# A change to a kernel

A Trainium2 kernel in raw Bass. Each change is traced through the code before it is run; then its result is given, and at the end why.

## The inputs

From the reference program:

~~~python
kernel_name = 'mk_macaron_d2_jaxref_r8_692c98'
~~~

The reference program's inputs, by name, type and shape:

~~~text
L0_attn_x: float32 [4, 1024, 128]
L0_attn_Wi: float32 [128, 128]
L0_attn_bi: float32 [128]
L0_attn_Wh: float32 [128, 128]
L0_attn_bh: float32 [128]
L0_ffn_w_up: float32 [512, 128]
L0_ffn_w_down: float32 [128, 512]
L1_attn_guidance_trajectories: float32 [64, 128]
L1_ffn_attn_mask: bool [512, 512]
L1_ffn_Wg: float32 [128, 16]
L1_ffn_Wq: float32 [16, 128, 64]
L1_ffn_bq: float32 [16, 64]
L1_ffn_Wkv: float32 [16, 128, 128]
L1_ffn_bkv: float32 [16, 128]
L1_ffn_Wo: float32 [16, 64, 128]
L1_ffn_bo: float32 [128]
L1_ffn_ln_g: float32 [128]
L1_ffn_ln_b: float32 [128]
~~~

## The kernel

This version passes the check below. Parts that the changes do not touch are left out, as marked.

~~~python
import math
from contextlib import ExitStack
import concourse.bass as bass
from concourse import mybir
fp32 = mybir.dt.float32
fp16 = mybir.dt.float16
bf16 = mybir.dt.bfloat16
ALU = mybir.AluOpType
ACT = mybir.ActivationFunctionType
P = 128
BATCH = 4
TIME = 1024
D = 128
FF = 512
BLOCKS = FF // P
STEPS = P // BATCH
TILES = TIME * BATCH // P
GUIDES = 64
WINDOW = 8
LN_EPS = 1e-5
RMS_EPS = 1e-8
MAG_EPS = 1e-6
WSUM_EPS = 1e-8
GUIDE = 0.4
HALF_MAX = 65504.0
LO = 2048.0
def build(nc, x, wup_t, wdown_t, wi_t, wh_t, b_i, b_h, guides, ln_g, ln_b, ident32, ident16, diag_mask,
          window_mats, window_eps, out):
    ctx = ExitStack()
    with ctx:
        def sb(name, shape, dt=fp32):
            return ctx.enter_context(nc.sbuf_tensor(name, shape, dt))
        def bank(name, dt=fp32):
            return ctx.enter_context(nc.psum_tensor(name, [P, 512], dt))
        def sem(name):
            return ctx.enter_context(nc.semaphore(name))
        X = sb("X", [P, TILES * D])
        up_w = sb("up_w", [P, FF], fp16)
        down_w = sb("down_w", [P, BLOCKS * D], fp16)
# ... lines 40 to 42 left out
        bias = sb("bias", [1, P])
# ... lines 44 to 59 left out
        w32 = sb("w32", [P, 2, FF])
        wtmp = sb("wtmp", [P, 2, FF])
        wsign = sb("wsign", [P, 2, FF])
        absum = sb("absum", [P, 2])
        warm = sb("warm", [P, 1])
        thr = sb("thr", [P, 2])
# ... lines 66 to 68 left out
        rbias1 = sb("rbias1", [1, 2, P])
# ... lines 70 to 81 left out
        F = {}
# ... lines 83 to 125 left out
        Z = [bank("Z0"), bank("Z1")]
        HF = bank("HF")
        U = [bank("U0"), bank("U1")]
        ZP = bank("ZP")
        DN = bank("DN")
        TA = bank("TA")
        T, A, T_pre = TA[:, 0:P], TA[:, 2 * P:2 * P + D + 1], DN[:, 0:P]
        S = {}
        for s in ("pre", "post"):
            for n in ("bn", "mv", "sd", "den", "scale", "xs", "xsT", "a_hi", "a_lo", "up0", "up1", "g0", "g1",
                      "ghi", "glo0", "glo1", "gram", "ss", "rms", "rden", "rs", "y"):
                S[s + n] = sem(s + "_" + n)
        for n in ("lnbn", "lnmv", "lnr", "xn", "xnT", "xnhi", "xnlo", "hT", "x2",
# ... lines 139 to 143 left out
                  "z", "h", "near", "zp", "guess", "hlo", "xi", "xi16", "stored",
                  "in_x0", "in_x1", "in_x", "in_up", "in_down", "ident", "in_mask", "in_r", "in_b1", "in_b", "in_g", "in_i16", "in_c", "in_ln",
                  "split", "stepT", "stepTs", "exT", "abs", "sign", "abs_down", "down", "vgate", "shifts", "ghi", "glo", "wcol", "thr_sum", "thr", "tern", "gprep", "gps", "gpe", "ones",
                  "pconst", "bsplit", "biased", "ones16", "lnready", "pads"):
            S[n] = sem(n)
# ... lines 149 to 151 left out
        def after(eng, name, n):
            if isinstance(n, int) and n <= 0:
                return
            eng.wait_ge(S[name], n)
        def tile_of(t):
            return X[:, bass.ds(t * D, D)]
        def stages(r, only=None):
            if only:
                return tuple(only == s for s in ("pre", "first", "traj", "last"))
            if isinstance(r, int):
                return (r + 1 < TILES, 0 <= r - 1 < TILES, 0 <= r - 2 < TILES, 0 <= r - 3 < TILES)
            return True, True, True, True
        def after_recurrence():
            third_last_end = {1: 1, 3: 6.1, 4: 9.1, 5: 9.15, 6: 9.2, 7: 9.3, 8: 44.6, 9: 44.7, 10: 44.8}
            second_last = {0: 1.1, 2: 2.05, 3: 2.1, 4: 3.1, 5: 6.05, 7: 1.2, 8: 7.5, 12: 8.5, 13: 8.6, 14: 12.5, 15: 18.5,
                           16: 18.6, 17: 18.7, 18: 25.1, 19: 25.2, 20: 31, 22: 34.2, 24: 36.1, 26: 36.2, 27: 40.5,
                           28: 41.3, 29: 43.5, 30: 44.5, 31: 55.2}
            second_last_end = {0: 41.45, 1: 55.5, 3: 57.1, 4: 59.2, 5: 61.6, 6: 59.35, 7: 59.5, 8: 59.6, 9: 68.5,
                               10: 68.6}
            final = {13: 41.1, 14: 41.2, 16: 43, 15: 43.6, 17: 46, 18: 55.1, 19: 41.4, 21: 49.5, 31: 59.1}
            final_end = {1: 59.25, 2: 59.3}
            placed = [(k, TILES, "first", k) for k in range(STEPS)]
            for k in range(STEPS):
                placed.append((third_last_end.get(k, k), TILES, "last", k))
                placed.append((second_last.get(k, k), TILES, "traj", k))
                placed.append((second_last_end.get(k, 60 + k), TILES + 1, "last", k))
                placed.append((final.get(k, k + (31 if k <= 10 else 29)), TILES + 1, "traj", k))
                placed.append((final_end.get(k, 60 + k), TILES + 2, "last", k))
            rank = {(TILES, "first"): 0, (TILES, "last"): 1, (TILES, "traj"): 2, (TILES + 1, "last"): 3,
                    (TILES + 1, "traj"): 4, (TILES + 2, "last"): 5}
            return [(r, stage, k) for _, r, stage, k in sorted(placed, key=lambda e: (e[0], rank[e[1], e[2]]))]
        def mixed(r):
            return DN[:, 0:P] if r == TILES else x2[1 - r % 2][:]
        def post_T(r):
            return ZP[:, 0:P] if isinstance(r, int) and r == TILES else T
        def down_bank(s, n):
            if s == "pre":
                return DN
            return Z[1] if isinstance(n, int) and n == TILES else U[0]
        def gram_bank(s, n):
            if s == "pre":
                return Z[1] if n == 1 else DN
            return DN if n == TILES else down_bank(s, n)
        def step_of(r):
            if isinstance(r, int) and r >= TILES:
                return (Z[0] if r == TILES else U[1])[:, 0:P]
            return diff[:]
        def is_last(r):
            return isinstance(r, int) and r == TILES + 1
        def scores(r, width, stage):
            if is_last(r):
                return (HF if stage == 1 else Z[1])[:, 0:width]
            return A[:, 0:width]
        def unit_bank(r):
            return DN[:, 0:P] if r == TILES + 1 else T
        def pre_count(r):
            return min(r + 2, TILES) if isinstance(r, int) else r + 2
        @block.sync
        def _(sp):
# ... lines 211 to 225 left out
            sp.dma_start(X[:, 0:D], x[0:P, :]).then_inc(S["in_x0"], 16)
            sp.dma_start(w32[:, 0, :], wup_t).then_inc(S["in_up"], 16)
            sp.dma_start(rbias1[:, 0, :], b_i).then_inc(S["in_b1"], 16)
            sp.dma_start(rbias1[:, 1, :], b_h).then_inc(S["in_b1"], 16)
            sp.dma_start(w32[:, 1, :].rearrange("p (b d) -> p b d", b=BLOCKS),
                         wdown_t.rearrange("(b p) d -> p b d", p=P)).then_inc(S["in_down"], 16)
# ... lines 232 to 247 left out
            def iteration(r, par):
                for k in range(STEPS):
                    moves(r, par, k)
# ... lines 251 to 256 left out
        def _(pool):
# ... lines 258 to 267 left out
            def bias_parts():
                pool.wait_ge(S["in_b"], 32)
                nc.gpsimd.tensor_tensor(bsum[:], rbias[:, 0, :], rbias[:, 1, :], ALU.add).then_inc(S["bsplit"], 1)
                pool.wait_ge(S["bsplit"], 1)
                nc.gpsimd.tensor_copy(bpart[:, 0, :], bsum[:]).then_inc(S["bsplit"], 1)
# ... lines 273 to 284 left out
                pool.wait_ge(S["bsplit"], 7)
                nc.gpsimd.tensor_tensor(bias_rows[:], bpart[:, 0, :], bpart[:, 1, :], ALU.add).then_inc(S["bsplit"], 1)
                pool.wait_ge(S["bsplit"], 9)
                nc.gpsimd.tensor_tensor(bias_rows[:], bias_rows[:], bpart[:, 2, :], ALU.add).then_inc(S["biased"], 1)
            def g_low(s, n, half):
                f = F[s]
                after(pool, s + f"g{half}", n)
                b = slice(2 * half, 2 * half + 2)
                nc.gpsimd.tensor_tensor(
                    f["g_parts"][:, b, 1, :], f["g"][:, half * 256:half * 256 + 256].rearrange("p (b c) -> p b c", b=2),
                    f["g_parts"][:, b, 0, :], ALU.subtract).then_inc(S[s + f"glo{half}"], 1)
            def root(dst, src, exponent, need, made, n):
                after(pool, need, n)
                nc.gpsimd.tensor_tensor(dst, src, exponent, ALU.pow).then_inc(S[made], 1)
            def fill(r, par, k, only=None):
                pre, first, traj, last = stages(r, only)
                n_pre, n_a, n_b, n_c = r + 2, r, r - 1, r - 2
                if r < 0 and k == 23:
                    root(F["pre"]["sd"][:], F["pre"]["mv"][:, :, 1], p_half[:], "premv", "presd", 4)
                if r == 0 and k == 3:
                    root(F["pre"]["sd"][:], F["pre"]["mv"][:, :, 1], p_half[:], "premv", "presd", 6)
                if r >= 0 and k == 21 and r + 3 < TILES:
                    root(F["pre"]["sd"][:], F["pre"]["mv"][:, :, 1], p_half[:], "premv", "presd", 2 * r + 8)
                if k == 1 and r < 0:
                    root(F["pre"]["sd"][:], F["pre"]["mv"][:, :, 1], p_half[:], "premv", "presd", 2 * n_pre)
                if k == 3 and first:
                    root(F["post"]["sd"][:], F["post"]["mv"][:, :, 1], p_half[:], "postmv", "postsd", 2 * n_a)
                if k == 4 and traj:
                    root(e_r[:], e_mv[:, 1:2], p_mhalf[:], "emv", "er", n_b)
                pc = 1 - par
                if k == 5 and last:
                    after(pool, "x5", n_c)
                    nc.gpsimd.tensor_tensor(N2[pc]["xb"][:], x5[pc][:], half_b[:], ALU.add).then_inc(S["n2xb"], 1)
                if k == 7 and last:
                    root(N2[pc]["r"][:], N2[pc]["mv"][:, 1:2], p_mhalf[:], "n2mv", "n2r", n_c)
                if k == 9 and pre and r >= 0:
                    g_low("pre", n_pre, 0)
                if k == 11 and pre and r >= 0:
                    g_low("pre", n_pre, 1)
                if k == 14 and traj and is_last(r):
                    root(irec[:], magc[:], p_mhalf[:], "magc", "irec", n_b)
# ... lines 326 to 334 left out
                if k == 17:
                    if pre:
                        root(F["pre"]["rms"][:], F["pre"]["ss"][:], p_half[:, 0:1], "press", "prerms", n_pre)
                if k == 18 and r == 0:
                    root(gscale[:], gmax2[:], p_half[:, 0:1], "gprep", "gps", 6)
                if k == 18 and first and r < TILES:
                    g_low("post", n_a, 1)
                if k == 22 and pre:
                    root(ln_r[:], ln_mv[:, 1:2], p_mhalf[:], "lnmv", "lnr", n_pre)
                if k == 22 and r == 0:
                    bias_parts()
# ... lines 346 to 357 left out
                if k == 29 - q and first:
                    if r == 1:
                        after(pool, "lnready", 2)
                    after(pool, "posty", n_a)
                    nc.gpsimd.tensor_tensor(N1["xb"][:], x3[:], half_b[:], ALU.add).then_inc(S["n1xb"], 1)
                if k == 30 - q and first:
                    root(N1["r"][:], N1["mv"][:, 1:2], p_mhalf[:], "n1mv", "n1r", n_a)
            def iteration(r, par):
                for k in range(STEPS):
                    fill(r, par, k)
# ... lines 368 to 372 left out
        def _(act):
            def step(r, par, k):
                cols = slice(BATCH * k, BATCH * k + BATCH)
                if not (r == 0 and k == 0):
                    act.wait_ge(z_ready, r * STEPS + k)
                nc.scalar.activation(HF[:, cols], Z[par][:, cols], ACT.Tanh).then_inc(h_ready, 1)
                nc.scalar.activation(h_near[par][:, cols], Z[par][:, cols], ACT.Tanh).then_inc(near_ready, 1)
            def foresee(r, par, k):
                cols = slice(BATCH * k, BATCH * k + BATCH)
                first = r == 0 and k == 0
                if first:
                    act.wait_ge(S["xi16"], 1)
                else:
                    act.wait_ge(zp_ready, r * STEPS + (k + 1))
                nc.scalar.activation(guess[par][:, cols], (Z[par] if first else ZP)[:, cols],
                                     ACT.Tanh).then_inc(guess_ready, 1)
            def high(dst, src, need, made, n, scale=1.0):
                after(act, need, n)
                nc.scalar.activation(dst, src, ACT.Copy, scale=scale).then_inc(S[made], 1)
            def gelu_high(s, n, half, told):
                after(act, s + f"up{half}", n)
                done = nc.scalar.activation(F[s]["g_parts"][:, 2 * half:2 * half + 2, 0, :],
                                            U[half][:, 0:256].rearrange("p (b c) -> p b c", b=2), ACT.Gelu)
                if told:
                    done.then_inc(S[s + "ghi"], 1)
            def gelu_full(s, n, half):
                nc.scalar.activation(F[s]["g"][:, half * 256:half * 256 + 256], U[half][:, 0:256],
                                     ACT.Gelu).then_inc(S[s + f"g{half}"], 1)
            def fill(r, par, k, only=None):
                pre, first, traj, last = stages(r, only)
                n_pre, n_a, n_b, n_c = r + 2, r, r - 1, r - 2
                if k == 0 and r == -1:
                    act.wait_ge(S["in_up"], 16)
                    nc.scalar.activation(wtmp[:, 0, :], w32[:, 0, :], ACT.Abs,
                                         accum_out=absum[:, 0:1]).then_inc(S["abs"], 1)
                    nc.scalar.activation(wsign[:, 0, :], w32[:, 0, :], ACT.Sign).then_inc(S["sign"], 1)
                    act.wait_ge(S["in_down"], 16)
                    nc.scalar.activation(wtmp[:, 1, :], w32[:, 1, :], ACT.Abs,
                                         accum_out=absum[:, 1:2]).then_inc(S["abs_down"], 1)
                if k == 3 and pre:
                    high(F["pre"]["a_hi"][:], T_pre, "prexsT", "prea_hi", n_pre)
                if k == 3 and r == -1:
                    nc.scalar.activation(wsign[:, 1, :], w32[:, 1, :], ACT.Sign).then_inc(S["sign"], 1)
                if k == 7 and pre:
                    gelu_high("pre", n_pre, 0, r == -1)
                if k == 8 and first:
                    high(F["post"]["a_hi"][:], post_T(r), "postxsT", "posta_hi", n_a)
                if k == 9 and first and r == TILES:
                    nc.scalar.activation(x2[1 - par][:], DN[:, 0:P], ACT.Copy).then_inc(S["x2"], 1)
                if k == 9 and pre:
                    gelu_full("pre", n_pre, 0)
                if k == 10 and pre:
                    gelu_high("pre", n_pre, 1, r == -1)
                if k == 11 and pre:
                    gelu_full("pre", n_pre, 1)
                if k == 12 and traj:
                    after(act, "diff", n_b)
                    nc.scalar.activation(sq_junk[:], step_of(r), ACT.Square, accum_out=mag2[:]).then_inc(S["mag2"], 1)
                if k == 14 and traj and is_last(r):
                    high(step_T[:], Z[0][:, 0:P], "stepT", "stepTs", 1)
                if k == 13 and first:
                    gelu_high("post", n_a, 0, r == TILES)
                if k == 14 and first:
                    gelu_full("post", n_a, 0)
                if k == (21 if is_last(r) else 15) and traj:
                    after(act, "mag", n_b)
                    nc.scalar.activation(mw[par][:], mag[:], ACT.Tanh, scale=2.0).then_inc(S["mw"], 1)
                if k == 16 and first:
                    gelu_high("post", n_a, 1, r == TILES)
                if k == 17 and traj and not is_last(r):
                    high(u_hi[:], unit_bank(r), "unitT", "uhi", n_b)
                if k == 28 and traj and is_last(r):
                    high(gate_hi[:], v[par][:, D:D + 1], "vgate", "ghi", n_b, 1.0 / LO)
                if k == 18 and first:
                    gelu_full("post", n_a, 1)
# ... lines 448 to 454 left out
                if k == 25 and pre:
                    high(xn_hi[:], T, "xnT", "xnhi", n_pre)
                if k == 27 and traj and is_last(r):
                    high(ex32[:], ZP[0:GUIDES, 0:P], "exT", "exhi", 1)
                if k == 27 and traj and not is_last(r):
                    high(ex_hi[:], ex[:], "ex", "exhi", n_b)
                if k == 31 and traj and not is_last(r):
                    high(v_hi[par][:], v[par][:], "v", "vhi", n_b, 1.0 / LO)
            def turn(r, par, k):
                fill(r, par, k)
                n, side = (r, par) if k + 1 < STEPS else (r + 1, 1 - par)
                if 0 <= n < TILES:
                    foresee(n, side, (k + 1) % STEPS)
                    step(n, side, (k + 1) % STEPS)
# ... lines 469 to 476 left out
        def _(dve):
            def step(r, par, k):
                cols = slice(BATCH * k, BATCH * k + BATCH)
                dve.wait_ge(h_ready, r * STEPS + (k + 1))
                nc.vector.tensor_tensor(h_lo[par][:, cols], HF[:, cols], guess[par][:, cols],
                                        ALU.subtract).then_inc(hlo_ready, 1)
            def stats(bn, src, made):
                nc.vector.bn_stats(bn[:, 0:6], src).then_inc(S[made], 1)
            def aggr(dst, src, need, made, n):
                after(dve, need, n)
                nc.vector.bn_aggr(dst, src).then_inc(S[made], 1)
            def aggr_pair(f, made, part, n):
                after(dve, made[:-2] + "bn", n)
                nc.vector.bn_aggr(f["mv"][:, part, :], f["bn"][:, 0:9 if part else 6]).then_inc(S[made], 1)
            def normalise(dst, src, mean, scale, need, made, n):
                after(dve, need, n)
                nc.vector.tensor_scalar(dst, src, mean, scale, ALU.subtract, ALU.mult).then_inc(S[made], 1)
            def gained(dst, src, mv, need, made, n):
                after(dve, need, n)
                nc.vector.scalar_tensor_tensor(dst, src, mv[:, 0:1], half_g[:], ALU.subtract,
                                               ALU.mult).then_inc(S[made], 1)
            def low(dst, src, hi, need, made, n):
                after(dve, need, n)
                nc.vector.tensor_tensor(dst, src, hi, ALU.subtract).then_inc(S[made], 1)
            def window_den(total, e_col):
                nc.vector.tensor_tensor(wden[:], total, weps[:, e_col:e_col + 1], ALU.max).then_inc(S["wden"], 1)
            def window_rec(n):
                after(dve, "wden", n)
                nc.vector.reciprocal(wrec[:], wden[:]).then_inc(S["wrec"], 1)
            def window_scale(n):
                after(dve, "wrec", n)
                nc.vector.tensor_tensor(wscale[:], wrec[:], gscale[:], ALU.mult).then_inc(S["wscale"], 1)
            def ffn_den(s, n):
                f = F[s]
                after(dve, s + "sd", n)
                nc.vector.scalar_tensor_tensor(f["den"][:], f["sd"][:, 1:2], RMS_EPS, f["sd"][:, 0:1],
                                               ALU.mult, ALU.add).then_inc(S[s + "den"], 1)
            def ffn_scale(s, n):
                f = F[s]
                after(dve, s + "den", n)
                nc.vector.reciprocal(f["scale"][:], f["den"][:]).then_inc(S[s + "scale"], 1)
            def g_low(s, n, half):
                f = F[s]
                after(dve, s + f"g{half}", n)
                b = slice(2 * half, 2 * half + 2)
                nc.vector.tensor_tensor(
                    f["g_parts"][:, b, 1, :], f["g"][:, half * 256:half * 256 + 256].rearrange("p (b c) -> p b c", b=2),
                    f["g_parts"][:, b, 0, :], ALU.subtract).then_inc(S[s + f"glo{half}"], 1)
            def sum_squares(s, n):
                f = F[s]
                after(dve, s + "gram", n)
                nc.vector.scalar_tensor_tensor(f["junk"][:], gram_bank(s, n)[:, P:3 * P], 1.0, dmask[:], ALU.mult, ALU.mult,
                                               accum_out=f["ss"][:]).then_inc(S[s + "ss"], 1)
            def out_den(s, n):
                f = F[s]
                after(dve, s + "rms", n)
                nc.vector.tensor_scalar(f["rden"][:], f["rms"][:], 2.0 / math.sqrt(FF), 2.0 * RMS_EPS,
                                        ALU.mult, ALU.add).then_inc(S[s + "rden"], 1)
            def out_scale(s, n):
                f = F[s]
                after(dve, s + "rden", n)
                nc.vector.reciprocal(f["rs"][:], f["rden"][:]).then_inc(S[s + "rs"], 1)
            def ffn_out(s, n, dst, res):
                f = F[s]
                after(dve, s + "rs", n)
                if s == "pre" and n == 1 or s == "post" and n == TILES:
                    dve.wait_ge(S["down"], 1 if s == "pre" else 2)
                nc.vector.scalar_tensor_tensor(dst, down_bank(s, n)[:, 0:P], f["rs"][:], res, ALU.mult,
                                               ALU.add).then_inc(S[s + "y"], 1)
            def fill(r, par, k, only=None):
                pre, first, traj, last = stages(r, only)
                n_pre, n_a, n_b, n_c = r + 2, r, r - 1, r - 2
                fp, fa = F["pre"], F["post"]
                pa, pb, pc = 1 - par, par, 1 - par
                prepared, ahead = r + 2 < TILES and r >= 0, r + 3 < TILES and r >= 0
                if r < 0:
                    if k == 0:
                        stats(fp["bn"], tile_of(0), "prebn")
                    if k == 1:
                        aggr_pair(fp, "premv", 0, 1)
                        aggr_pair(fp, "premv", 1, 1)
                    if k == 3:
                        ffn_den("pre", 1)
                        ffn_scale("pre", 1)
                    if k == 4:
                        normalise(fp["xs"][:], tile_of(0), fp["mv"][:, 0, 0:1], fp["scale"][:], "prescale", "prexs", 1)
                    if k == 6:
                        low(fp["a_lo"][:], T_pre, fp["a_hi"][:], "prea_hi", "prea_lo", 1)
                    if k == 9:
                        thresholds(1)
                        down_weights(0)
                        g_low("pre", 1, 0)
                    if k == 10:
                        g_low("pre", 1, 1)
                        down_weights(1)
                    if k == 18:
                        split_high()
                        split_rest(0)
                    if k == 21:
                        dve.wait_ge(S["in_x1"], 16)
                        stats(fp["bn"], tile_of(1), "prebn")
                        split_rest(1)
                    if k == 22:
                        aggr_pair(fp, "premv", 0, 2)
                        split_rest(2)
                        aggr_pair(fp, "premv", 1, 2)
                    if k == 25:
                        ffn_den("pre", 2)
                        ffn_scale("pre", 2)
                    if k == 27:
                        normalise(fp["xs"][:], tile_of(1), fp["mv"][:, 0, 0:1], fp["scale"][:], "prescale", "prexs", 2)
                if r == 0:
                    if k == 1:
                        stats(fp["bn"], tile_of(2), "prebn")
                    if k == 2:
                        aggr_pair(fp, "premv", 0, 3)
                        aggr_pair(fp, "premv", 1, 3)
                if r == TILES - 1:
                    second_last_first(r, par, k)
                if k == 0 and traj and r != TILES:
                    residual(pb, n_b)
                if k == 1 and first:
                    after(dve, "hT", n_a)
                    if r < TILES:
                        nc.vector.tensor_tensor(x2[pa][:], DN[:, 0:P], x1[pa][:], ALU.add).then_inc(S["x2"], 1)
                        after(dve, "x2", n_a)
                    stats(fa["bn"], mixed(r), "postbn")
# ... lines 604 to 621 left out
                if k == 4:
                    if pre and r >= 0:
                        low(fp["a_lo"][:], T_pre, fp["a_hi"][:], "prea_hi", "prea_lo", n_pre)
                    if last:
                        after(dve, "wscale", n_c)
                        if r == TILES + 2:
                            after(dve, "win", n_c)
                        nc.vector.scalar_tensor_tensor(x5[pc][:], scores(r, D, 2), wscale[:], x4[pc][:], ALU.mult,
                                                       ALU.add).then_inc(S["x5"], 1)
                if k == 5:
                    if first:
# ... lines 633 to 649 left out
                if k == 9:
                    if first:
                        low(fa["a_lo"][:], post_T(r), fa["a_hi"][:], "posta_hi", "posta_lo", n_a)
                    if last:
                        after(dve, "n2t", n_c)
                        after(dve, "n2xb" if r == TILES + 1 else "n2r", n_c)
                        nc.vector.scalar_tensor_tensor(tile_of(r - 3), N2[pc]["t"][:], N2[pc]["r"][:], N2[pc]["xb"][:], ALU.mult,
                                                       ALU.add).then_inc(S["x6"], 1)
                if k == 11 and traj and r < TILES:
                    after(dve, "shift", 32 * n_b)
# ... lines 660 to 696 left out
                if k == 28 and traj and is_last(r):
                    after(dve, "ghi", 1)
                    nc.vector.scalar_tensor_tensor(gate_lo[:], gate_hi[:], -LO, v[pb][:, D:D + 1], ALU.mult,
                                                   ALU.add).then_inc(S["glo"], 1)
                if k == 19:
                    if pre:
# ... lines 703 to 707 left out
                if k == 20:
                    if pre:
                        ffn_out("pre", n_pre, x1[1 - par][:], tile_of(r + 1))
                    if ahead:
                        aggr_pair(fp, "premv", 1, r + 4)
                    if traj:
                        w = GUIDES if is_last(r) else P
                        after(dve, "th", n_b)
                        nc.vector.tensor_scalar(omt[:, 0:w], th[:, 0:w], -1.0, 1.0, ALU.mult, ALU.add).then_inc(S["omt"], 1)
                if k == 21 and pre:
                    after(dve, "prey", n_pre)
                    stats(ln_bn, x1[1 - par][:], "lnbn")
                    aggr(ln_mv[:], ln_bn, "lnbn", "lnmv", n_pre)
                if k in ((22,) if is_last(r) else (22, 24)) and traj:
                    half = (k - 22) // 2
                    c = slice(half * P // 2, (half + 1) * P // 2)
                    after(dve, "vn" if half else "omt", n_b)
                    nc.vector.reciprocal(rec[:, c], omt[:, c]).then_inc(S[f"rec{half}"], 1)
                if k == 23 and pre:
                    normalise(xn[:], x1[1 - par][:], ln_mv[:, 0:1], ln_r[:], "lnr", "xn", n_pre)
# ... lines 728 to 776 left out
                if k == 30:
                    if here:
                        aggr(N1["mv"][:], N1["bn"], "n1bn", "n1mv", n_a)
                    if traj:
                        after(dve, "infl" if is_last(r) else "c2", n_b)
                        nc.vector.scalar_tensor_tensor(v[pb][:, 0:D], scores(r, D, 1), c2[:], vn[:], ALU.mult,
                                                       ALU.add).then_inc(S["v"], 1)
                if k == 31:
                    if here:
                        gained(N1["t"][:], x3[:], N1["mv"], "n1mv", "n1t", n_a)
                    if traj and not is_last(r):
                        after(dve, "vhi", n_b)
                        nc.vector.scalar_tensor_tensor(v_lo[pb][:], v_hi[pb][:], -LO, v[pb][:], ALU.mult,
                                                       ALU.add).then_inc(S["vlo"], 1)
                    if traj and r == TILES + 1:
                        after(dve, "wcol", 1)
# ... lines 793 to 797 left out
            def residual(p, n):
                after(dve, "n1t", n)
                after(dve, "n1r", n)
                nc.vector.scalar_tensor_tensor(x4[p][:], N1["t"][:], N1["r"][:], N1["xb"][:], ALU.mult,
                                               ALU.add).then_inc(S["x4"], 1)
            def second_last_first(r, par, k):
                if k == 23:
# ... lines 805 to 819 left out
            def turn(r, par, k):
                if r == -1:
                    first_tile(k)
                prepare_guides(r, k)
                fill(r, par, k)
                n, side = (r, par) if k + 1 < STEPS else (r + 1, 1 - par)
                if 0 <= n < TILES:
                    step(n, side, (k + 1) % STEPS)
            def thresholds(i):
                dve.wait_ge(S["thr_sum"], i + 1)
                nc.vector.tensor_scalar(thr[:, i:i + 1], (A, HF)[i][:, 0:1], 0.5 / (FF * D), None,
                                        ALU.mult).then_inc(S["thr"], 1)
            def up_weights():
                dve.wait_ge(S["sign"], 1)
                dve.wait_ge(S["thr"], 1)
                for c in (slice(0, FF // 2), slice(FF // 2, FF)):
                    nc.vector.scalar_tensor_tensor(up_w[:, c], wtmp[:, 0, c], thr[:, 0:1], wsign[:, 0, c], ALU.is_gt,
                                                   ALU.mult).then_inc(S["tern"], 1)
            def down_weights(half):
                dve.wait_ge(S["sign"], 2)
                dve.wait_ge(S["thr"], 2)
                c = slice(half * FF // 2, half * FF // 2 + FF // 2)
                nc.vector.scalar_tensor_tensor(down_w[:, c], wtmp[:, 1, c], thr[:, 1:2], wsign[:, 1, c], ALU.is_gt,
                                               ALU.mult).then_inc(S["tern"], 1)
            def split_high():
                dve.wait_ge(S["in_b1"], 32)
                nc.vector.tensor_tensor(bias[:], rbias1[0:1, 0, :], rbias1[0:1, 1, :], ALU.add).then_inc(S["tern"], 1)
                dve.wait_ge(S["in_r"], 32)
                nc.vector.tensor_scalar(wh_low[:], rw32[:, 1, :], HALF_MAX, -HALF_MAX, ALU.min,
                                        ALU.max).then_inc(S["tern"], 1)
                for i, w in enumerate((wi_parts, wh_parts)):
                    nc.vector.tensor_copy(w[:, 0, :], rw32[:, i, :]).then_inc(S["split"], 1)
            def split_rest(part):
                for i, w in enumerate((wi_parts, wh_parts)):
                    dve.wait_ge(S["split"], 2 * part + 1 + i)
                    if part == 0:
                        nc.vector.tensor_tensor(rtmp[:, i, :], rw32[:, i, :], w[:, 0, :],
                                                ALU.subtract).then_inc(S["split"], 1)
                    if part == 1:
                        nc.vector.tensor_copy(w[:, 1, :], rtmp[:, i, :]).then_inc(S["split"], 1)
                    if part == 2:
                        nc.vector.tensor_tensor(w[:, 2, :], rtmp[:, i, :], w[:, 1, :],
                                                ALU.subtract).then_inc(S["tern"], 1)
            def first_tile(k):
                if k == 0:
                    dve.wait_ge(S["in_x0"], 16)
                if k == 5:
                    thresholds(0)
                    up_weights()
                if k == 16:
                    dve.wait_ge(S["in_mask"], 16)
            def prepare_guides(r, k):
                if (r, k) == (0, 6):
                    dve.wait_ge(S["in_g"], 16)
                    dve.wait_ge(S["pads"], 2)
                    nc.vector.tensor_tensor(gwork[:], g32[:], g32[:], ALU.mult).then_inc(S["gprep"], 1)
                if (r, k) == (0, 7):
                    dve.wait_ge(S["gprep"], 1)
                    nc.vector.reduce_sum(gsm[:, 0:1], gwork[:], mybir.AxisListType.X).then_inc(S["gprep"], 1)
                if (r, k) == (0, 8):
                    nc.vector.reduce_max(gsm[:, 1:2], gwork[:], mybir.AxisListType.X).then_inc(S["gprep"], 1)
# ... lines 881 to 942 left out
        def _(pe):
            def mm(dst, stationary, moving, start, stop):
                return nc.tensor.matmul(dst, stationary, moving, start=start, stop=stop, skip_group_check=True)
            def loaded(dst, stationary, moving, start, stop):
                return nc.tensor.add_instruction(mybir.InstMatmult(
                    name=nc.get_next_instruction_name(), start_tensor_calc=start, stop_tensor_calc=stop,
                    ldweights=False, bass_skip_group_check=True, tile_size=(P, P), tile_position=(0, 0),
                    engine=nc.tensor.engine, ins=[nc.tensor.lower_ap(moving), nc.tensor.lower_ap(stationary)],
                    outs=[nc.tensor.lower_ap(dst)]))
            def before(par, k):
                end = BATCH * k if k else P
                return par if k else 1 - par, slice(end - BATCH, end)
            def input_copy(r, k):
                if r == 0:
                    pe.wait_ge(S["xi16"], 1)
                else:
                    pe.wait_ge(guess_ready, r * STEPS)
                return mm(ZP[:, 0:P], id16[:], xi16[:], True, False)
            def ahead_step(r, par, k):
                cols = slice(BATCH * k, BATCH * k + BATCH)
                side, last = before(par, k)
                nc.tensor.ldweights(wh_low[:])
                pe.wait_ge(near_ready, r * STEPS + k)
                loaded(ZP[:, cols], wh_low[:], h_near[side][:, last], False, True).then_inc(zp_ready, 1)
                for part in (2, 1, 0):
                    mm(Z[par][:, cols], wh_parts[:, part, :], guess[side][:, last], False, False)
            def low_step(r, par, k):
                cols = slice(BATCH * k, BATCH * k + BATCH)
                side, last = before(par, k)
                if k == 11 and r >= 1:
                    after(pe, "preg0", min(r + 2, TILES))
                nc.tensor.ldweights(wh_low[:])
                pe.wait_ge(hlo_ready, r * STEPS + k)
                loaded(Z[par][:, cols], wh_low[:], h_lo[side][:, last], False, True).then_inc(z_ready, 1)
            def up(s, n, i):
                half, part, second = i // 4, i // 2 % 2, i % 2
                b = 2 * half + second
                if s == "post" and i == 4:
                    after(pe, "preg1", min(n + 2, TILES))
                if i in (0, 2):
                    after(pe, s + ("a_lo" if part else "a_hi"), n)
                a = F[s]["a_lo" if part else "a_hi"]
                last = mm(U[half][:, second * P:second * P + P], up_w[:, b * P:b * P + P], a[:],
                          i % 4 == 0, part == 1)
                if i in (3, 7):
                    last.then_inc(S[s + f"up{half}"], 1)
            def down(s, n, i):
                b, part = i // 2, i % 2
                if i in (0, 4):
                    after(pe, s + f"glo{i // 4}", n)
                mm(down_bank(s, n)[:, 0:P], F[s]["g_parts"][:, b, part, :], down_w[:, b * D:b * D + D], i == 0, i == 7)
            def gram(s, b, opens=True):
                g = F[s]["g_parts"]
                last = mm(down_bank(s, 0)[:, P:3 * P], g[:, b, 0, :], g[:, b, :, :].rearrange("p a c -> p (a c)"),
                          opens and b == 0, b == BLOCKS - 1)
                if b == BLOCKS - 1:
                    last.then_inc(S[s + "gram"], 1)
            def down_and_gram(s, n):
                g, d, q = F[s]["g_parts"], down_bank(s, n), gram_bank(s, n)
                def products(half, part, which):
                    for b in (2 * half, 2 * half + 1):
                        if which == "down":
                            done = mm(d[:, 0:P], g[:, b, part, :], down_w[:, b * D:b * D + D], b + part == 0, False)
                        else:
                            done = mm(q[:, (1 + part) * P:(2 + part) * P], g[:, b, 0, :], g[:, b, part, :],
                                      b + part == 0, False)
                    return done
                if s == "post":
                    after(pe, "x2", TILES)
                after(pe, s + "ghi", 1)
                products(0, 0, "gram")
                if s == "post":
                    products(0, 0, "down")
                after(pe, s + "ghi", 2)
                products(1, 0, "gram")
                if s == "pre":
                    pe.wait_ge(S["tern"], 3)
                    products(0, 0, "down")
                after(pe, s + "glo0", n)
                products(0, 1, "gram")
                if s == "pre":
                    products(0, 1, "down")
                else:
                    products(1, 0, "down")
                after(pe, s + "glo1", n)
                products(1, 1, "gram").then_inc(S[s + "gram"], 1)
                if s == "pre":
                    pe.wait_ge(S["tern"], 4)
                    products(1, 0, "down")
                else:
                    products(0, 1, "down")
                products(1, 1, "down").then_inc(S["down"], 1)
            def transpose(src, need, n, made, dst):
                after(pe, need, n)
                nc.tensor.transpose(dst, src, id32[:]).then_inc(S[made], 1)
            def biases(par):
                mm(Z[1 - par][:, 0:P], bias_rows[:], ones16[:], True, False)
            def first_biases(i):
                mm(Z[i][:, 0:P], bias[:], ones32[0:1, :], True, False)
            def input_product(n, par, i):
                if i in (0, 3):
                    after(pe, "xnlo" if i else "xnhi", n)
                w, a = [(wi_parts[:, 2, :], xn_hi[:]), (wi_parts[:, 1, :], xn_hi[:]), (wi_parts[:, 0, :], xn_hi[:]),
                        (wi_parts[:, 1, :], xn_lo[:]), (wi_parts[:, 0, :], xn_lo[:])][i]
                last = mm(Z[1 - par][:, 0:P], w, a, False, False)
                if i == 4:
                    last.then_inc(S["xi"], 1)
            def fill(r, par, k, only=None):
# ... lines 1051 to 1094 left out
                if k in (5, 6) and pre:
                    if r == -1:
                        pe.wait_ge(S["tern"], k - 4)
                    for i in range(4):
                        up("pre", r + 2, 4 * (k - 5) + i)
# ... lines 1100 to 1144 left out
                    dots = scores(r, P, 1)
                    mm(dots, guide_hat[:, 0, :], u_hi[:], True, False)
                    mm(dots, guide_hat[:, 1, :], u_hi[:], False, False)
                    mm(dots, guide_hat[:, 0, :], u_lo[:], False, True).then_inc(S["dots"], 1)
                if k == 20 and first and r < TILES:
                    for i in range(4, 8):
                        down("post", r, i)
                halves = (18, 21) if r == TILES - 1 else (21, 22)
                if k in halves and first and r < TILES:
                    gram("post", 2 * halves.index(k), r < TILES - 1)
                    gram("post", 2 * halves.index(k) + 1)
                if r == -1 and k == 19:
                    pe.wait_ge(S["tern"], 5)
                    pe.wait_ge(S["press"], 1)
                    first_biases(0)
                    first_biases(1)
                if k == 24 and pre:
                    if r in (0, 1):
                        pe.wait_ge(S["gprep"], 18 if r else 6)
                    transpose(xn[:], "xn", r + 2, "xnT", T)
                if k == 26 and pre:
                    if r == -1:
                        pe.wait_ge(S["tern"], 8)
                    for i in range(4):
                        input_product(r + 2, par, i)
# ... lines 1170 to 1176 left out
                    mm(scores(r, D, 1), ex32[:], gval[:], True, True).then_inc(S["infl"], 1)
                    after(pe, "glo", 1)
                    gates = (gate_hi[:], gate_lo[:], v_hi[1 - par][:, D:D + 1], v_lo[1 - par][:, D:D + 1])
                    for i, g in enumerate(gates):
                        done = mm(U[0][:, 0:1], wmats[:, i, :], g, i == 0, i == 3)
                    done.then_inc(S["wcol"], 1)
                if k == 28 and traj and not is_last(r):
                    after(pe, "exlo", r - 1)
                    infl = scores(r, D + 1, 1)
                    mm(infl, ex_hi[:], guide_val[:, 0, :], True, False)
                    mm(infl, ex_hi[:], guide_val[:, 1, :], False, False)
                    mm(infl, ex_lo[:], guide_val[:, 0, :], False, True).then_inc(S["infl"], 1)
                if r == -1 and k in (1, 3):
                    i = k // 3
                    pe.wait_ge(S["abs_down" if i else "abs"], 1)
                    mm((A, HF)[i][:, 0:1], ones32[:], absum[:, i:i + 1], True, True).then_inc(S["thr_sum"], 1)
                if r == 0 and k == 9:
                    pe.wait_ge(S["gprep"], 3)
                    nc.tensor.transpose(A[0:1, 0:GUIDES], gsm[:, 1:2], id32[0:GUIDES, 0:GUIDES]).then_inc(S["gpe"], 1)
                if r == 0 and k == 16:
                    pe.wait_ge(S["gprep"], 5)
                    mm(A[:, 64:65], ones32[0:1, :], gone[0:1, 1:2], True, True).then_inc(S["gpe"], 1)
                if r == 1 and k == 16:
                    pe.wait_ge(S["gprep"], 11)
                    nc.tensor.transpose(A[:, 0:GUIDES], gwork[:], id32[0:GUIDES, 0:GUIDES]).then_inc(S["gpe"], 1)
            def turn(r, par, k):
# ... lines 1203 to 1224 left out
    for to in range(STEPS):
# ... lines 1226 to 1243 left out
def kernel(**inputs):
# ... lines 1245 to 1269 left out
    args = [nc.dram_tensor(n, a.shape, mybir.dt.from_np(a.dtype), kind="ExternalInput").ap() for n, a in arrays.items()]
    out = nc.dram_tensor("result", (TIME * BATCH, D), fp32, kind="ExternalOutput").ap()
# ... lines 1272 to 1276 left out
~~~

## The check

Each version is built for the chip and then run in the instruction-level simulator with its race detector on. The run must end, and the outputs must be finite and agree with the reference within bounds. A version can fail by a data race, a semaphore race, a deadlock, NaN or inf, wrong values, a read of memory that it has not written, or a refusal by the build. The simulator fills memory that was never written with NaN and refuses most reads of bytes that still belong to an earlier tile.

## Change 1, to the kernel above

~~~diff
--- before.py
+++ after.py
@@ -162,13 +162,13 @@
                 return (r + 1 < TILES, 0 <= r - 1 < TILES, 0 <= r - 2 < TILES, 0 <= r - 3 < TILES)
             return True, True, True, True
         def after_recurrence():
-            third_last_end = {1: 1, 3: 6.1, 4: 9.1, 5: 9.15, 6: 9.2, 7: 9.3, 8: 44.6, 9: 44.7, 10: 44.8}
+            third_last_end = {1: 1, 3: 6.1, 4: 9.1, 5: 9.15, 6: 9.2, 7: 9.3, 8: 40.4, 9: 41.15, 10: 41.2}
             second_last = {0: 1.1, 2: 2.05, 3: 2.1, 4: 3.1, 5: 6.05, 7: 1.2, 8: 7.5, 12: 8.5, 13: 8.6, 14: 12.5, 15: 18.5,
                            16: 18.6, 17: 18.7, 18: 25.1, 19: 25.2, 20: 31, 22: 34.2, 24: 36.1, 26: 36.2, 27: 40.5,
                            28: 41.3, 29: 43.5, 30: 44.5, 31: 55.2}
             second_last_end = {0: 41.45, 1: 55.5, 3: 57.1, 4: 59.2, 5: 61.6, 6: 59.35, 7: 59.5, 8: 59.6, 9: 68.5,
                                10: 68.6}
-            final = {13: 41.1, 14: 41.2, 16: 43, 15: 43.6, 17: 46, 18: 55.1, 19: 41.4, 21: 49.5, 31: 59.1}
+            final = {13: 41.1, 14: 41.2, 16: 43, 15: 43.45, 17: 55.05, 18: 55.1, 19: 41.4, 21: 49.5, 31: 59.1}
             final_end = {1: 59.25, 2: 59.3}
             placed = [(k, TILES, "first", k) for k in range(STEPS)]
             for k in range(STEPS):
@@ -299,9 +299,9 @@
             def fill(r, par, k, only=None):
                 pre, first, traj, last = stages(r, only)
                 n_pre, n_a, n_b, n_c = r + 2, r, r - 1, r - 2
-                if r < 0 and k == 23:
+                if r < 0 and k == 27:
                     root(F["pre"]["sd"][:], F["pre"]["mv"][:, :, 1], p_half[:], "premv", "presd", 4)
-                if r == 0 and k == 3:
+                if r == 0 and k == 6:
                     root(F["pre"]["sd"][:], F["pre"]["mv"][:, :, 1], p_half[:], "premv", "presd", 6)
                 if r >= 0 and k == 21 and r + 3 < TILES:
                     root(F["pre"]["sd"][:], F["pre"]["mv"][:, :, 1], p_half[:], "premv", "presd", 2 * r + 8)
@@ -406,13 +406,12 @@
                     nc.scalar.activation(wtmp[:, 0, :], w32[:, 0, :], ACT.Abs,
                                          accum_out=absum[:, 0:1]).then_inc(S["abs"], 1)
                     nc.scalar.activation(wsign[:, 0, :], w32[:, 0, :], ACT.Sign).then_inc(S["sign"], 1)
+                if k == 3 and pre:
+                    high(F["pre"]["a_hi"][:], T_pre, "prexsT", "prea_hi", n_pre)
+                if k == 3 and r == -1:
                     act.wait_ge(S["in_down"], 16)
                     nc.scalar.activation(wtmp[:, 1, :], w32[:, 1, :], ACT.Abs,
                                          accum_out=absum[:, 1:2]).then_inc(S["abs_down"], 1)
-                if k == 3 and pre:
-                    high(F["pre"]["a_hi"][:], T_pre, "prexsT", "prea_hi", n_pre)
-                if k == 3 and r == -1:
-                    nc.scalar.activation(wsign[:, 1, :], w32[:, 1, :], ACT.Sign).then_inc(S["sign"], 1)
                 if k == 7 and pre:
                     gelu_high("pre", n_pre, 0, r == -1)
                 if k == 8 and first:
@@ -425,6 +424,8 @@
                     gelu_high("pre", n_pre, 1, r == -1)
                 if k == 11 and pre:
                     gelu_full("pre", n_pre, 1)
+                if k == 11 and r == -1:
+                    nc.scalar.activation(wsign[:, 1, :], w32[:, 1, :], ACT.Sign).then_inc(S["sign"], 1)
                 if k == 12 and traj:
                     after(act, "diff", n_b)
                     nc.scalar.activation(sq_junk[:], step_of(r), ACT.Square, accum_out=mag2[:]).then_inc(S["mag2"], 1)
@@ -562,33 +563,37 @@
                         normalise(fp["xs"][:], tile_of(0), fp["mv"][:, 0, 0:1], fp["scale"][:], "prescale", "prexs", 1)
                     if k == 6:
                         low(fp["a_lo"][:], T_pre, fp["a_hi"][:], "prea_hi", "prea_lo", 1)
+                        up_weights(1)
+                    if k == 7:
+                        split_high()
                     if k == 9:
-                        thresholds(1)
-                        down_weights(0)
                         g_low("pre", 1, 0)
                     if k == 10:
                         g_low("pre", 1, 1)
+                        thresholds(1)
+                        down_weights(0)
+                    if k == 18:
                         down_weights(1)
-                    if k == 18:
-                        split_high()
+                        sum_biases()
+                    if k == 22:
                         split_rest(0)
-                    if k == 21:
+                    if k == 24:
+                        split_rest(1)
+                        split_rest(2)
+                    if k == 27:
                         dve.wait_ge(S["in_x1"], 16)
                         stats(fp["bn"], tile_of(1), "prebn")
-                        split_rest(1)
-                    if k == 22:
                         aggr_pair(fp, "premv", 0, 2)
-                        split_rest(2)
                         aggr_pair(fp, "premv", 1, 2)
-                    if k == 25:
+                if r == 0:
+                    if k == 0:
                         ffn_den("pre", 2)
                         ffn_scale("pre", 2)
-                    if k == 27:
+                    if k == 1:
                         normalise(fp["xs"][:], tile_of(1), fp["mv"][:, 0, 0:1], fp["scale"][:], "prescale", "prexs", 2)
-                if r == 0:
-                    if k == 1:
+                    if k == 4:
                         stats(fp["bn"], tile_of(2), "prebn")
-                    if k == 2:
+                    if k == 5:
                         aggr_pair(fp, "premv", 0, 3)
                         aggr_pair(fp, "premv", 1, 3)
                 if r == TILES - 1:
@@ -829,12 +834,12 @@
                 dve.wait_ge(S["thr_sum"], i + 1)
                 nc.vector.tensor_scalar(thr[:, i:i + 1], (A, HF)[i][:, 0:1], 0.5 / (FF * D), None,
                                         ALU.mult).then_inc(S["thr"], 1)
-            def up_weights():
+            def up_weights(half):
                 dve.wait_ge(S["sign"], 1)
                 dve.wait_ge(S["thr"], 1)
-                for c in (slice(0, FF // 2), slice(FF // 2, FF)):
-                    nc.vector.scalar_tensor_tensor(up_w[:, c], wtmp[:, 0, c], thr[:, 0:1], wsign[:, 0, c], ALU.is_gt,
-                                                   ALU.mult).then_inc(S["tern"], 1)
+                c = slice(half * FF // 2, half * FF // 2 + FF // 2)
+                nc.vector.scalar_tensor_tensor(up_w[:, c], wtmp[:, 0, c], thr[:, 0:1], wsign[:, 0, c], ALU.is_gt,
+                                               ALU.mult).then_inc(S["tern"], 1)
             def down_weights(half):
                 dve.wait_ge(S["sign"], 2)
                 dve.wait_ge(S["thr"], 2)
@@ -842,13 +847,14 @@
                 nc.vector.scalar_tensor_tensor(down_w[:, c], wtmp[:, 1, c], thr[:, 1:2], wsign[:, 1, c], ALU.is_gt,
                                                ALU.mult).then_inc(S["tern"], 1)
             def split_high():
-                dve.wait_ge(S["in_b1"], 32)
-                nc.vector.tensor_tensor(bias[:], rbias1[0:1, 0, :], rbias1[0:1, 1, :], ALU.add).then_inc(S["tern"], 1)
                 dve.wait_ge(S["in_r"], 32)
                 nc.vector.tensor_scalar(wh_low[:], rw32[:, 1, :], HALF_MAX, -HALF_MAX, ALU.min,
                                         ALU.max).then_inc(S["tern"], 1)
                 for i, w in enumerate((wi_parts, wh_parts)):
                     nc.vector.tensor_copy(w[:, 0, :], rw32[:, i, :]).then_inc(S["split"], 1)
+            def sum_biases():
+                dve.wait_ge(S["in_b1"], 32)
+                nc.vector.tensor_tensor(bias[:], rbias1[0:1, 0, :], rbias1[0:1, 1, :], ALU.add).then_inc(S["tern"], 1)
             def split_rest(part):
                 for i, w in enumerate((wi_parts, wh_parts)):
                     dve.wait_ge(S["split"], 2 * part + 1 + i)
@@ -865,7 +871,7 @@
                     dve.wait_ge(S["in_x0"], 16)
                 if k == 5:
                     thresholds(0)
-                    up_weights()
+                    up_weights(0)
                 if k == 16:
                     dve.wait_ge(S["in_mask"], 16)
             def prepare_guides(r, k):
@@ -1154,7 +1160,7 @@
                     gram("post", 2 * halves.index(k), r < TILES - 1)
                     gram("post", 2 * halves.index(k) + 1)
                 if r == -1 and k == 19:
-                    pe.wait_ge(S["tern"], 5)
+                    pe.wait_ge(S["tern"], 6)
                     pe.wait_ge(S["press"], 1)
                     first_biases(0)
                     first_biases(1)
@@ -1186,8 +1192,8 @@
                     mm(infl, ex_hi[:], guide_val[:, 0, :], True, False)
                     mm(infl, ex_hi[:], guide_val[:, 1, :], False, False)
                     mm(infl, ex_lo[:], guide_val[:, 0, :], False, True).then_inc(S["infl"], 1)
-                if r == -1 and k in (1, 3):
-                    i = k // 3
+                if r == -1 and k in (1, 7):
+                    i = k // 7
                     pe.wait_ge(S["abs_down" if i else "abs"], 1)
                     mm((A, HF)[i][:, 0:1], ones32[:], absum[:, i:i + 1], True, True).then_inc(S["thr_sum"], 1)
                 if r == 0 and k == 9:
~~~

### Trace

1. Hunks in order.
- `after_recurrence`: the tail positions of `last` 8, 9, 10 at r = TILES move to 40.4, 41.15, 41.2. `traj` 15 and 17 at r = TILES + 1 move to 43.45 and 55.05.
- Pool `fill`: the roots on `F["pre"]["sd"]` move from k = 23 to 27 (r < 0) and from k = 3 to 6 (r = 0); semaphores `premv`, `presd`.
- Activation `fill`: the Abs of the down weights moves from k = 0 to k = 3, and the second Sign from k = 3 to k = 11; `wtmp`, `absum`, `wsign`, `abs_down`, `sign`.
- Vector `fill`: `up_weights(1)` at k = 6, `split_high` at 7, `thresholds(1)` and `down_weights(0)` at 10, `down_weights(1)` and `sum_biases` at 18, the split rests at 22 and 24. Tile 1's statistics move to k = 27 and its scale to r = 0; tile 2's statistics move to k = 4 and 5. Semaphores `tern`, `split`, `prebn`.
- `up_weights` takes a half; `split_high` loses the bias sum, which becomes `sum_biases`; `first_tile` calls `up_weights(0)`.
- Tensor engine: the `first_biases` wait rises from `tern` 5 to 6, and the second threshold matmul moves from k = 3 to k = 7 (bank HF).

2. The tail. Printed `traj` work for the last tile includes `if k == (21 if is_last(r) else 15) and traj`, so on the Activation queue step 15 does nothing printed. Step 17 at 55.05 now follows steps 20 to 26, whose defaults are 49 to 55. What Vector and Tensor do at steps 15 and 17 lies in left-out parts of `fill`. The order cannot be settled from the printed lines, and is left open.

3. Pool roots. Does the root at r = -1, k = 27 form a cycle with Vector? It waits for `premv` 4, incremented by the two `aggr_pair` calls at Vector k = 27, which need `in_x1` and `prebn` 2. Vector then uses the result at r = 0, k = 0: `ffn_den("pre", 2)` waits `presd` 2. The root for tile 2 waits `premv` 6, made by Vector at r = 0, k = 5, after `ffn_den` has read `sd` and incremented `preden`. `ffn_scale` waits on `preden` before the later aggregates, so `sd` is not overwritten under its reader. No cycle appears here.

4. Activation moves and the second threshold. Abs at k = 3 increments `abs_down`; Tensor at k = 7 uses `i = k // 7`, giving 0 at k = 1 and 1 at k = 7, and waits on `abs_down`. It increments `thr_sum` to 2. Vector's `thresholds(1)` at k = 10 waits for `thr_sum` 2, and `down_weights` waits for `sign` 2 and `thr` 2. The second Sign comes after `gelu_full("pre", n_pre, 1)` on the Activation queue. Vector's preceding `g_low("pre", 1, 1)` also needs that gelu, so the wait on `sign` can be met. The `wtmp` half written by Abs is covered through `abs_down`, the matmul, `thr_sum` and `thr`.

5. `tern` is one counter for several buffers. In the old code Vector incremented it in this order:
- 1 and 2: the two halves of `up_w`.
- 3 and 4: the two halves of `down_w`.
- 5: `bias`.
- 6: `wh_low`.
- 7 and 8: the two last parts of the split.

In the new code the order is:
- k = 5: `up_w` half 0, value 1.
- k = 6: `up_w` half 1, value 2.
- k = 7: `wh_low` in `split_high`, value 3.
- k = 10: `down_w` half 0, value 4.
- k = 18: `down_w` half 1, value 5; then `bias`, value 6.
- k = 24: `split_rest(2)`, values 7 and 8.

6. Readers against those values. `up("pre", ...)` waits `k - 4`, that is 1 at k = 5 and 2 at k = 6: still right. `first_biases` waits 6, which now means `bias`: right. `input_product` waits 8: right. In `down_and_gram` the lines are `pe.wait_ge(S["tern"], 3)` before `products(0, 0, "down")`, and `pe.wait_ge(S["tern"], 4)` before `products(1, 0, "down")`. The diff does not alter them. Value 3 is now `wh_low` and value 4 is `down_w` half 0. Each wait is one short for the bytes behind it.

7. Does some other wait close the gap for half 0? `products(0, 0, "down")` reads `down_w[:, 0:256]` (b = 0, 1). Its predecessors are `preghi` 1 and 2, two gelus on Activation, and `tern` 3. Vector writes those columns at k = 10 only after `g_low("pre", 1, 1)`, which waits `preg1`, incremented by the later `gelu_full` at Activation k = 11, and after `sign` 2, which follows that gelu. Nothing here makes Tensor wait for this write; the later `preglo0` comes from k = 9 and precedes it as well. The call site is in the left-out part of `fill`, but the function's own waits were the ones guarding these reads.

8. Half 1. `products(1, 0, "down")` reads `down_w[:, 256:512]` after `preglo1` and `tern` 4. `preglo1` is incremented at k = 10 before `down_weights(0)`, and `tern` 4 by that write itself. The write of half 1 is at k = 18, value 5. Tensor can therefore read those columns while Vector has not yet reached k = 18. The overview page of the Trainium skill says engines run independently and meet only through semaphores, so program position k gives no order between the two queues. The later `first_biases` wait of 6, at Tensor k = 19, covers half 1, but that is after the use if the call precedes k = 19. Since `first_biases` also waits `press` 1, whose gram comes from this function, the call must indeed come earlier on the Tensor queue.

9. That last point covers half 0 too: `pregram` for tile 0 has to be issued before k = 19's `press` wait, or that wait could never be met. So neither read can borrow the wait of 6.

10. What would be read? No earlier write of `down_w` is printed, so an early read takes NaN filling, which could reach `DN`, `x1` and the outputs. The unordered pair, a Vector write and a Tensor read of the same SBUF bytes, exists on every schedule, whatever the timing.

11. Other new reads. `sum_biases` waits `in_b1` 32, as before. `split_high` at k = 7 waits `in_r` 32, and `split_rest` keeps its `split` counts: part 0 waits 1 and 2, part 1 waits 3 and 4, part 2 waits 5 and 6. Increments are two each, so these hold.

12. Weighing. The first fault expected is the stale `tern` 3 and 4 in `down_and_gram`, for which the counter was renumbered on the Vector side only. It is met while tile 0 is prepared, long before the open tail order of step 2. The race detector should report the unordered access to `down_w`; NaN or a read of unwritten memory is the alternative form of the same fault.

Verdict before the run: it fails with a data race (chance of passing: 4 in 100).

### Result

The version read memory that it had not written, or went out of bounds.

~~~text
RuntimeError: Attempt to read data for sbuf tensor down_w (id: 8) accessed memory that's uninitialized
~~~

## Trying a fix

Step 6 found this fault: the uninitialized `down_w` in the message is read behind the stale `tern` 3 and 4 in `down_and_gram`. The two halves now produce values 4 and 5, so each wait has to rise by one; `up`, `first_biases` and `input_product` already match.

~~~diff
--- before.py
+++ after.py
@@ -1023,5 +1023,5 @@
                 products(1, 0, "gram")
                 if s == "pre":
-                    pe.wait_ge(S["tern"], 3)
+                    pe.wait_ge(S["tern"], 4)
                     products(0, 0, "down")
                 after(pe, s + "glo0", n)
@@ -1034,5 +1034,5 @@
                 products(1, 1, "gram").then_inc(S[s + "gram"], 1)
                 if s == "pre":
-                    pe.wait_ge(S["tern"], 4)
+                    pe.wait_ge(S["tern"], 5)
                     products(1, 0, "down")
                 else:
~~~

Each half of `down_w` is now waited for by the value its own write produces. The wait for 5 stands after the `pregram` increment, so Vector can square the gram and still reach k = 18; the wait for 4 needs only the gelus and the k = 7 threshold matmul, likely queued earlier. No cycle shows. The remaining risk is the tail order left open in step 2, which the first fault could have hidden. Chance of passing: 89 in 100.

The patched version passed the check.

The run confirms that waits of 4 and 5 suffice together. The message does not name the half that was read, neither hunk was run alone, and the patched version was not run on a chip. The patch cures the fault and gives up no part of the change. The forecast's "needs only the gelus and the k = 7 threshold matmul" is too narrow: `down_weights` also has `dve.wait_ge(S["sign"], 2)`, met by the Sign at k = 11. Its "likely queued earlier" rests on a left-out call, as does the place where Vector squares the gram; that the patched run ended bears both out.

## Why change 1 failed

On a counter shared by several buffers, a wait by itself protects a read only if its count cannot be reached before the write of those bytes has completed. The rule comes from the code's counts and from the Trainium skill's overview, where engines run independently and meet only through semaphores. Before the change, the third and fourth increments were the writes of the two halves, so the old counts were exact.

On hardware the result could be wrong too: a matmul could take stale bytes as down weights. That is not run.

The trace in hindsight. The forecast kind of failure, a data race, was wrong, though the cause was reached. The fault lies in step 12, which chose "The race detector should report the unordered access to `down_w`" and kept the unwritten read as the alternative.

Step 10 had already noted that no earlier write of `down_w` is printed. Step 7 had the order: the read of half 0 needs `preghi` 2 and `tern` 3, while its write needs `preg1` and `sign` 2, both incremented later on the Activation queue. A read that is likely to run first meets bytes never written, and the stated check refuses that read. Weighing those two steps together pointed to a read of unwritten memory.

Step 10 also said an early read "takes NaN filling, which could reach" the outputs; here the simulator stopped at the read itself. The inference in steps 8 and 9 that the call precedes the waits of k = 19 rests on the `press` wait and stands. The tail order of step 2 was left open; the patched version keeps it and passed.

To carry over. When a change reorders, adds or removes increments of one counting semaphore that guards several buffers, list which write makes each value and recheck every wait on it. If a reader whose wait is too low is likely to run before the buffer's first write, expect the simulator to report an unwritten read.
